# A change to a kernel

A Trainium2 kernel in raw Bass. Each change is traced through the code before it is run; then its result is given, and at the end why.

## The inputs

From the reference program:

~~~python
kernel_name = 'mk_rec_standalone_d1_rec_r8_14d24b'
~~~

The reference program's inputs, by name, type and shape:

~~~text
r_history_ids: int32 [512, 200]
r_history_mask: bool [512, 200]
r_target_ids: int32 [512]
L0_rec_emb: float32 [12500, 64]
L0_rec_W1a: float32 [256, 128]
L0_rec_b1a: float32 [128]
L0_rec_W2a: float32 [128, 1]
L0_rec_b2a: float32 [1]
L0_rec_W1p: float32 [256, 128]
L0_rec_b1p: float32 [128]
L0_rec_W2p: float32 [128, 1]
L0_rec_b2p: float32 [1]
~~~

## The kernel

This version passes the check below.

~~~python
from contextlib import ExitStack
import concourse.bass as bass
from concourse import mybir
F32 = mybir.dt.float32
I32 = mybir.dt.int32
U32 = mybir.dt.uint32
ALU = mybir.AluOpType
ACT = mybir.ActivationFunctionType
AX = mybir.AxisListType
P = 128
CHUNK = 8
HALF = 4
RING = 5
BLOCK = RING * CHUNK
NEG_MASK = -3e38
NEG_START = -1e37
def din_attention(nc, ids, mask, target, emb, w1a, b1a, w2a, b2a, w1p, b1p, w2p, b2p, out):
    B, T = ids.shape
    V, D = emb.shape
    H = w1a.shape[1]
    G = B // P
    N = T // BLOCK
    assert B == G * P and T == N * BLOCK and 2 * D == P and H == P
    with ExitStack() as ctx:
        def sb(name, shape, dt=F32):
            return ctx.enter_context(nc.sbuf_tensor(name, shape, dt))
        def psum(name, shape):
            return ctx.enter_context(nc.psum_tensor(name, shape, F32))
        def sem(name):
            return ctx.enter_context(nc.semaphore(name))
        raw_ids = sb("raw_ids", [P, G, T], I32)
        wrap = sb("wrap", [P, G * T])
        row_idx = sb("row_idx", [P, G * T + BLOCK], U32)
        raw_target = sb("raw_target", [P, G], I32)
        wrap_target = sb("wrap_target", [P, G])
        target_idx = sb("target_idx", [P, G], U32)
        mask_u8 = sb("mask_u8", [P, G, T], mybir.dt.uint8)
        neg_bias = sb("neg_bias", [P, G * T])
        ident = sb("ident", [P, P])
        w_feat = sb("w_feat", [P, H])
        w_diff = sb("w_diff", [D, H])
        w_target = sb("w_target", [D, H])
        wp_feat = sb("wp_feat", [P, H])
        wp_diff = sb("wp_diff", [D, H])
        wp_target = sb("wp_target", [D, H])
        w2a_sb = sb("w2a_sb", [H, 1])
        w2p_sb = sb("w2p_sb", [H, 1])
        b1a_sb = sb("b1a_sb", [H, 1])
        b1p_sb = sb("b1p_sb", [H, 1])
        b2a_sb = sb("b2a_sb", [P, 1])
        b2p_sb = sb("b2p_sb", [1, 1])
        t_rows = sb("t_rows", [P, G, D])
        t_cols = sb("t_cols", [D, G, P])
        c_row = sb("c_row", [H, G, P])
        idx = sb("idx", [P, BLOCK], U32)
        hist = sb("hist", [P, RING, CHUNK + 1, 2, D])
        neg_score = sb("neg_score", [P, RING, CHUNK + 1])
        prob = sb("prob", [P, RING, CHUNK + 1])
        count = sb("count", [P, RING, CHUNK + 1])
        prob_sum = sb("prob_sum", [P, CHUNK + 1])
        weighted = sb("weighted", [P, CHUNK + 1, D])
        feat = sb("feat", [P, 2, HALF, P])
        hidden = sb("hidden", [H, 2, HALF, P])
        relu = sb("relu", [H, 2, HALF, P])
        denom = sb("denom", [P, 1])
        inv = sb("inv", [P, 1])
        user = sb("user", [P, 2, D])
        user_feat = sb("user_feat", [P, P])
        user_relu = sb("user_relu", [H, P])
        logits = sb("logits", [1, B])
        ps_h = psum("ps_h", [P, 2, HALF, P])
        ps_hidden = psum("ps_hidden", [H, 2, HALF, P])
        ps_score = psum("ps_score", [P, 2, 512])
        ps_misc = psum("ps_misc", [P, 512])
        ps_pred = psum("ps_pred", [P, 512])
        ids_in, target_in, mask_in = sem("ids_in"), sem("target_in"), sem("mask_in")
        weights_in, out_stored = sem("weights_in"), sem("out_stored")
        zeroed, ident_ready = sem("zeroed"), sem("ident_ready")
        target_clamp, ids_clamp, mask_step = sem("target_clamp"), sem("ids_clamp"), sem("mask_step")
        target_idx_ready, targets_gathered = sem("target_idx_ready"), sem("targets_gathered")
        weights_folded, targets_transposed = sem("weights_folded"), sem("targets_transposed")
        t_cols_ready, c_row_product = sem("t_cols_ready"), sem("c_row_product")
        c_row_ready, constants_ready, state_reset = sem("c_row_ready"), sem("constants_ready"), sem("state_reset")
        idx_staged, chunk_begun = sem("idx_staged"), sem("chunk_begun")
        gathered = [sem(f"gathered{s}") for s in range(RING)]
        product_ready = sem("product_ready")
        h_transposed, feat_ready, hidden_product = sem("h_transposed"), sem("feat_ready"), sem("hidden_product")
        hidden_ready, relu_ready, scores_ready = sem("hidden_ready"), sem("relu_ready"), sem("scores_ready")
        neg_score_ready, max_ready, probs_ready = sem("neg_score_ready"), sem("max_ready"), sem("probs_ready")
        weighted_ready, sums_ready, denom_ready = sem("weighted_ready"), sem("sums_ready"), sem("denom_ready")
        user_ready, user_transposed, user_feat_ready = sem("user_ready"), sem("user_transposed"), sem("user_feat_ready")
        pred_product, pred_relu_ready, logit_product = sem("pred_product"), sem("pred_relu_ready"), sem("logit_product")
        logits_ready = sem("logits_ready")
        WEIGHT_LOADS = 14
        block = ctx.enter_context(nc.Block())
        @block.sync
        def _(sp):
            sp.dma_start(raw_target[:, :], target).then_inc(target_in, 16)
            sp.dma_start(raw_ids[:, :, :], ids.rearrange("(g p) t -> p g t", p=P)).then_inc(ids_in, 16)
            sp.dma_start(mask_u8[:, :, :], mask.rearrange("(g p) t -> p g t", p=P)).then_inc(mask_in, 16)
            for w1, feat_w, diff_w, target_w in ((w1a, w_feat, w_diff, w_target),
                                                 (w1p, wp_feat, wp_diff, wp_target)):
                sp.dma_start(feat_w[0:D, :], w1[0:D, :]).then_inc(weights_in, 16)
                sp.dma_start(target_w[:, :], w1[D:2 * D, :]).then_inc(weights_in, 16)
                sp.dma_start(diff_w[:, :], w1[2 * D:3 * D, :]).then_inc(weights_in, 16)
                sp.dma_start(feat_w[D:2 * D, :], w1[3 * D:4 * D, :]).then_inc(weights_in, 16)
            sp.dma_start(w2a_sb[:, :], w2a).then_inc(weights_in, 16)
            sp.dma_start(w2p_sb[:, :], w2p).then_inc(weights_in, 16)
            sp.dma_start(b1a_sb[:, :], b1a.rearrange("(h a) -> h a", a=1)).then_inc(weights_in, 16)
            sp.dma_start(b1p_sb[:, :], b1p.rearrange("(h a) -> h a", a=1)).then_inc(weights_in, 16)
            sp.dma_start(b2a_sb[:, :], b2a.rearrange("(h a) -> h a", a=1).broadcast_to([P, 1])).then_inc(weights_in, 16)
            sp.dma_start(b2p_sb[:, :], b2p.rearrange("(h a) -> h a", a=1)).then_inc(weights_in, 16)
            sp.wait_ge(logits_ready, G)
            sp.dma_start(out.rearrange("(a b) -> a b", a=1), logits[:, :]).then_inc(out_stored, 16)
            sp.wait_ge(out_stored, 16)
        @block.gpsimd
        def _(pool):
            nc.gpsimd.memset(ident[:, :], 0.0).then_inc(zeroed, 1)
            pool.wait_ge(zeroed, 1)
            nc.gpsimd.affine_select(out=ident[:, :], in_=ident[:, :], compare_op=ALU.not_equal, fill=1.0,
                                    base=0, pattern=[[-1, P]], channel_multiplier=1).then_inc(ident_ready, 1)
            pool.wait_ge(target_idx_ready, 1)
            for g in range(G):
                pool.indirect_dma_start(t_rows[:, g, :], None, emb,
                                        bass.IndirectOffsetOnAxis(target_idx[:, g:g + 1], 0)
                                        ).then_inc(targets_gathered, 16)
            with pool.Fori(0, G * N) as n:
                for s in range(RING):
                    pool.wait_ge(idx_staged, n * RING + (s + 1))
                    pool.sem_inc(chunk_begun)
                    for j in range(CHUNK):
                        col = s * CHUNK + j
                        pool.indirect_dma_start(hist[:, s, j, 0, :], None, emb,
                                                bass.IndirectOffsetOnAxis(idx[:, col:col + 1], 0)
                                                ).then_inc(gathered[s], 16)
        @block.tensor
        def _(pe):
            pe.wait_ge(ident_ready, 1)
            pe.wait_ge(targets_gathered, 16 * G)
            for g in range(G):
                last = nc.tensor.transpose(ps_misc[0:D, g * P:(g + 1) * P], t_rows[:, g, :], ident[:, :])
            last.then_inc(targets_transposed, 1)
            pe.wait_ge(weights_folded, 4)
            pe.wait_ge(t_cols_ready, 1)
            nc.tensor.matmul(ps_pred[:, :], w_target[:, :], t_cols[:, :, :].rearrange("d g p -> d (g p)"),
                             start=True, stop=True).then_inc(c_row_product, 1)
            pe.wait_ge(c_row_ready, 1)
            with pe.Fori(0, G) as g:
                with pe.Fori(0, N) as i:
                    n = g * N + i
                    first = n * (2 * RING)
                    for step in range(2 * RING + 2):
                        if 1 <= step <= 2 * RING:
                            half = (step - 1) % 2
                            pe.wait_ge(feat_ready, first + step)
                            if step >= 3:
                                pe.wait_ge(hidden_ready, first + (step - 2))
                            nc.tensor.matmul(ps_hidden[:, half, :, :].rearrange("h a b -> h (a b)"), w_feat[:, :],
                                             feat[:, half, :, :].rearrange("f a b -> f (a b)"),
                                             start=True, stop=True).then_inc(hidden_product, 1)
                        if step >= 2:
                            s, half = (step - 2) // 2, step % 2
                            pe.wait_ge(relu_ready, first + (step - 1))
                            if half == 0 and s >= 1:
                                pe.wait_ge(neg_score_ready, n * RING + s)
                            for j in range(HALF):
                                col = s * CHUNK + half * HALF + j
                                last = nc.tensor.matmul(ps_score[:, s % 2, col:col + 1], relu[:, half, j, :],
                                                        w2a_sb[:, :], start=True, stop=True)
                            last.then_inc(scores_ready, 1)
                        if step < 2 * RING:
                            s, half = step // 2, step % 2
                            if half == 0:
                                pe.wait_ge(gathered[s], (n + 1) * (16 * CHUNK))
                                pe.wait_ge(product_ready, n * RING + (s + 1))
                            if step >= 2:
                                pe.wait_ge(feat_ready, first + (step - 1))
                            for j in range(HALF):
                                last = nc.tensor.transpose(
                                    ps_h[:, half, j, :],
                                    hist[:, s, half * HALF + j, :, :].rearrange("p a d -> p (a d)"), ident[:, :])
                            last.then_inc(h_transposed, 1)
                pe.wait_ge(user_ready, (g + 1) * 2)
                nc.tensor.transpose(ps_misc[:, 0:P], user[:, :, :].rearrange("p a d -> p (a d)"), ident[:, :]
                                    ).then_inc(user_transposed, 1)
                nc.tensor.matmul(ps_pred[:, 0:P], wp_target[:, :],
                                 t_cols[:, bass.ds(g, 1), :].rearrange("d a p -> d (a p)"), start=True, stop=False)
                pe.wait_ge(user_feat_ready, g + 1)
                nc.tensor.matmul(ps_pred[:, 0:P], wp_feat[:, :], user_feat[:, :],
                                 start=False, stop=True).then_inc(pred_product, 1)
                pe.wait_ge(pred_relu_ready, g + 1)
                nc.tensor.matmul(ps_misc[0:1, P:2 * P], w2p_sb[:, :], user_relu[:, :],
                                 start=True, stop=True).then_inc(logit_product, 1)
        @block.scalar
        def _(act):
            act.wait_ge(c_row_product, 1)
            act.wait_ge(weights_in, 16 * WEIGHT_LOADS)
            nc.scalar.activation(c_row[:, :, :].rearrange("h g p -> h (g p)"), ps_pred[:, :], ACT.Identity,
                                 bias=b1a_sb[:, 0:1]).then_inc(c_row_ready, 1)
            with act.Fori(0, G) as g:
                with act.Fori(0, N) as i:
                    n = g * N + i
                    first = n * (2 * RING)
                    def relus(q):
                        act.wait_ge(hidden_ready, first + (q + 1))
                        if q >= 2:
                            act.wait_ge(scores_ready, first + (q - 1))
                        nc.scalar.activation(relu[:, q % 2, :, :], hidden[:, q % 2, :, :], ACT.Relu
                                             ).then_inc(relu_ready, 1)
                    def probs(s):
                        act.wait_ge(max_ready, n * RING + (s + 1))
                        nc.scalar.activation(prob[:, s, :], neg_score[:, s, :], ACT.Exp, scale=-1.0,
                                             bias=neg_score[:, (s + 1) % RING, CHUNK:CHUNK + 1]
                                             ).then_inc(probs_ready, 1)
                    def features(q):
                        act.wait_ge(h_transposed, first + (q + 1))
                        if q >= 2:
                            act.wait_ge(hidden_product, first + (q - 1))
                        nc.scalar.copy(feat[:, q % 2, :, :], ps_h[:, q % 2, :, :]).then_inc(feat_ready, 1)
                    for step in range(2 * RING + 2):
                        if 1 <= step <= 2 * RING:
                            relus(step - 1)
                        if step < 2 * RING:
                            features(step)
                        if step >= 3 and step % 2 == 1:
                            probs((step - 3) // 2)
                act.wait_ge(user_transposed, g + 1)
                nc.scalar.copy(user_feat[:, :], ps_misc[:, 0:P]).then_inc(user_feat_ready, 1)
                act.wait_ge(pred_product, g + 1)
                nc.scalar.activation(user_relu[:, :], ps_pred[:, 0:P], ACT.Relu,
                                     bias=b1p_sb[:, 0:1]).then_inc(pred_relu_ready, 1)
                act.wait_ge(logit_product, g + 1)
                nc.scalar.activation(logits[0:1, bass.ds(g * P, P)], ps_misc[0:1, P:2 * P], ACT.Identity,
                                     bias=b2p_sb[0:1, 0:1]).then_inc(logits_ready, 1)
        @block.vector
        def _(dve):
            def clamp(raw, wrapped, done, steps, before):
                nc.vector.tensor_scalar(wrapped, raw, 0, V, ALU.is_lt, ALU.mult).then_inc(steps, 1)
                dve.wait_ge(steps, before + 1)
                nc.vector.tensor_tensor(wrapped, wrapped, raw, ALU.add).then_inc(steps, 1)
                dve.wait_ge(steps, before + 2)
                return nc.vector.tensor_scalar(done, wrapped, 0, V - 1, ALU.max, ALU.min)
            dve.wait_ge(target_in, 16)
            clamp(raw_target[:, :], wrap_target[:, :], target_idx[:, :], target_clamp, 0
                  ).then_inc(target_idx_ready, 1)
            dve.wait_ge(ids_in, 16)
            flat_ids = raw_ids[:, :, :].rearrange("p g t -> p (g t)")
            clamp(flat_ids[:, 0:BLOCK], wrap[:, 0:BLOCK], row_idx[:, 0:BLOCK], ids_clamp, 0).then_inc(ids_clamp, 1)
            dve.wait_ge(ids_clamp, 3)
            nc.vector.tensor_copy(idx[:, :], row_idx[:, 0:BLOCK]).then_inc(idx_staged, RING)
            clamp(flat_ids[:, BLOCK:], wrap[:, BLOCK:], row_idx[:, BLOCK:G * T], ids_clamp, 3).then_inc(ids_clamp, 1)
            nc.vector.memset(row_idx[:, G * T:], 0).then_inc(ids_clamp, 1)
            dve.wait_ge(ids_clamp, 7)
            dve.wait_ge(weights_in, 16 * WEIGHT_LOADS)
            for feat_w, diff_w, target_w in ((w_feat, w_diff, w_target), (wp_feat, wp_diff, wp_target)):
                nc.vector.tensor_tensor(feat_w[0:D, :], feat_w[0:D, :], diff_w[:, :], ALU.add
                                        ).then_inc(weights_folded, 1)
                nc.vector.tensor_tensor(target_w[:, :], target_w[:, :], diff_w[:, :], ALU.subtract
                                        ).then_inc(weights_folded, 1)
            dve.wait_ge(mask_in, 16)
            nc.vector.tensor_scalar(neg_bias[:, :], mask_u8[:, :, :].rearrange("p g t -> p (g t)"),
                                    NEG_MASK, -NEG_MASK, ALU.mult, ALU.add).then_inc(mask_step, 1)
            dve.wait_ge(mask_step, 1)
            nc.vector.tensor_scalar(neg_bias[:, :], neg_bias[:, :], b2a_sb[:, 0:1], None, ALU.subtract
                                    ).then_inc(mask_step, 1)
            dve.wait_ge(mask_step, 2)
            nc.vector.memset(count[:, :, :], 1.0).then_inc(constants_ready, 1)
            dve.wait_ge(targets_transposed, 1)
            nc.vector.tensor_copy(t_cols[:, :, :].rearrange("d g p -> d (g p)"), ps_misc[0:D, :]
                                  ).then_inc(t_cols_ready, 1)
            dve.wait_ge(constants_ready, 1)
            dve.wait_ge(c_row_ready, 1)
            with dve.Fori(0, G) as g:
                nc.vector.memset(hist[:, 0, CHUNK, 0, :], 0.0).then_inc(state_reset, 1)
                nc.vector.memset(count[:, 0, CHUNK:CHUNK + 1], 0.0).then_inc(state_reset, 1)
                nc.vector.memset(neg_score[:, 0, CHUNK:CHUNK + 1], -NEG_START).then_inc(state_reset, 1)
                with dve.Fori(0, N) as i:
                    n = g * N + i
                    first = n * (2 * RING)
                    chunks = n * RING
                    def products(s):
                        dve.wait_ge(gathered[s], (n + 1) * (16 * CHUNK))
                        nc.vector.tensor_tensor(hist[:, s, 0:CHUNK, 1, :], hist[:, s, 0:CHUNK, 0, :],
                                                t_rows[:, bass.ds(g, 1), :].broadcast_to([P, CHUNK, D]),
                                                ALU.mult).then_inc(product_ready, 1)
                    def hidden_sum(q):
                        dve.wait_ge(hidden_product, first + (q + 1))
                        if q >= 2:
                            dve.wait_ge(relu_ready, first + (q - 1))
                        nc.vector.tensor_tensor(hidden[:, q % 2, :, :], ps_hidden[:, q % 2, :, :],
                                                c_row[:, bass.ds(g, 1), :].broadcast_to([H, HALF, P]), ALU.add).then_inc(hidden_ready, 1)
                    def maximum(s):
                        if s == 0:
                            dve.wait_ge(state_reset, (g + 1) * 3)
                        dve.wait_ge(scores_ready, first + (2 * s + 2))
                        nc.vector.scalar_tensor_tensor(
                            out=neg_score[:, s, 0:CHUNK], in0=ps_score[:, s % 2, s * CHUNK:(s + 1) * CHUNK],
                            scalar=-1.0, in1=neg_bias[:, bass.ds(n * BLOCK + s * CHUNK, CHUNK)],
                            op0=ALU.mult, op1=ALU.add).then_inc(neg_score_ready, 1)
                        dve.wait_ge(neg_score_ready, chunks + (s + 1))
                        nc.vector.tensor_reduce(neg_score[:, (s + 1) % RING, CHUNK:CHUNK + 1], neg_score[:, s, :],
                                                AX.X, ALU.min).then_inc(max_ready, 1)
                    def running_sums(s):
                        dve.wait_ge(probs_ready, chunks + (s + 1))
                        nc.vector.tensor_tensor(weighted[:, :, :], hist[:, s, :, 0, :],
                                                prob[:, s, :].unsqueeze(2).broadcast_to([P, CHUNK + 1, D]), ALU.mult
                                                ).then_inc(weighted_ready, 1)
                        nc.vector.tensor_tensor_reduce(
                            out=prob_sum[:, :], in0=prob[:, s, :], in1=count[:, s, :], scale=1.0, scalar=0.0,
                            op0=ALU.mult, op1=ALU.add,
                            accum_out=count[:, (s + 1) % RING, CHUNK:CHUNK + 1]).then_inc(sums_ready, 1)
                        dve.wait_ge(weighted_ready, chunks + (s + 1))
                        nc.vector.tensor_reduce(hist[:, (s + 1) % RING, CHUNK, 0, :],
                                                weighted[:, :, :].rearrange("p j d -> p d j"),
                                                AX.X, ALU.add).then_inc(sums_ready, 1)
                        nc.vector.tensor_copy(idx[:, s * CHUNK:(s + 1) * CHUNK],
                                              row_idx[:, bass.ds((n + 1) * BLOCK + s * CHUNK, CHUNK)]
                                              ).then_inc(idx_staged, 1)
                        dve.wait_ge(sums_ready, (chunks + (s + 1)) * 2)
                    for step in range(2 * RING + 2):
                        if step < 2 * RING and step % 2 == 0:
                            products(step // 2)
                        if 1 <= step <= 2 * RING:
                            hidden_sum(step - 1)
                        if step >= 3 and step % 2 == 1:
                            maximum((step - 3) // 2)
                            running_sums((step - 3) // 2)
                nc.vector.tensor_scalar(denom[:, :], count[:, 0, CHUNK:CHUNK + 1], 1e-8, None, ALU.max
                                        ).then_inc(denom_ready, 1)
                dve.wait_ge(denom_ready, g * 2 + 1)
                nc.vector.reciprocal(inv[:, :], denom[:, :]).then_inc(denom_ready, 1)
                dve.wait_ge(denom_ready, g * 2 + 2)
                nc.vector.tensor_scalar(user[:, 0, :], hist[:, 0, CHUNK, 0, :], inv[:, 0:1], None, ALU.mult
                                        ).then_inc(user_ready, 1)
                dve.wait_ge(user_ready, g * 2 + 1)
                nc.vector.tensor_tensor(user[:, 1, :], user[:, 0, :],
                                        t_rows[:, bass.ds(g, 1), :].rearrange("p a d -> p (a d)"), ALU.mult
                                        ).then_inc(user_ready, 1)
def kernel(**inputs):
    import numpy as np
    import concourse.bacc as bacc
    from concourse import mybir as mb
    from concourse.bass_utils import run_bass_kernel_spmd
    nc = bacc.Bacc("TRN2", target_bir_lowering=False, num_devices=1)
    order = ["r_history_ids", "r_history_mask", "r_target_ids", "L0_rec_emb", "L0_rec_W1a", "L0_rec_b1a",
             "L0_rec_W2a", "L0_rec_b2a", "L0_rec_W1p", "L0_rec_b1p", "L0_rec_W2p", "L0_rec_b2p"]
    arrays, args = {}, []
    for name in order:
        a = np.ascontiguousarray(inputs[name])
        if name == "r_target_ids":
            a = np.ascontiguousarray(a.reshape(-1, P).T)
        arrays[name] = a
        args.append(nc.dram_tensor(name, a.shape, mb.dt.from_np(a.dtype), kind="ExternalInput").ap())
    out = nc.dram_tensor("logits_out", (inputs["r_target_ids"].shape[0],), mb.dt.float32,
                         kind="ExternalOutput").ap()
    din_attention(nc, *args, out)
    r = run_bass_kernel_spmd(nc, [arrays], core_ids=[0])
    return r.results[0]["logits_out"]
~~~

## The check

Each version is built for the chip and then run in the instruction-level simulator with its race detector on. The run must end, and the outputs must be finite and agree with the reference within bounds. A version can fail by a data race, a semaphore race, a deadlock, NaN or inf, wrong values, a read of memory that it has not written, or a refusal by the build. The simulator fills memory that was never written with NaN and refuses most reads of bytes that still belong to an earlier tile. The race detector takes semaphore waits and drains, with what follows from them, as order. Queue order serves between TensorE's matmuls and transposes, except in the row-tile case below; on another engine it does not order a compute instruction's write after an earlier compute instruction's read, whatever the distance. It also counts as data races, when nothing orders them, two engines on one PSUM bank and 32-partition quadrant, reads included; two matmuls from different row tiles of one tiling mode into one bank and quadrant; and two Pool instructions in which different Q7 cores both read or both write the same 16 partitions, the cores being counted from each operand's start partition. A wait on an engine's compute instruction covers its earlier compute instructions. Most reads of SBUF or PSUM bytes last written under another tensor's name are refused, padding included.

## Change 1, to the kernel above

~~~diff
--- before.py
+++ after.py
@@ -43,15 +43,15 @@
         wp_feat = sb("wp_feat", [P, H])
         wp_diff = sb("wp_diff", [D, H])
         wp_target = sb("wp_target", [D, H])
-        w2a_sb = sb("w2a_sb", [H, 1])
+        w2a_row = sb("w2a_row", [P, H])
         w2p_sb = sb("w2p_sb", [H, 1])
-        b1a_sb = sb("b1a_sb", [H, 1])
+        b1a_row = sb("b1a_row", [P, H])
         b1p_sb = sb("b1p_sb", [H, 1])
         b2a_sb = sb("b2a_sb", [P, 1])
         b2p_sb = sb("b2p_sb", [1, 1])
         t_rows = sb("t_rows", [P, G, D])
         t_cols = sb("t_cols", [D, G, P])
-        c_row = sb("c_row", [H, G, P])
+        c_row = sb("c_row", [P, G, H])
         idx = sb("idx", [P, BLOCK], U32)
         hist = sb("hist", [P, RING, CHUNK + 1, 2, D])
         neg_score = sb("neg_score", [P, RING, CHUNK + 1])
@@ -60,8 +60,9 @@
         prob_sum = sb("prob_sum", [P, CHUNK + 1])
         weighted = sb("weighted", [P, CHUNK + 1, D])
         feat = sb("feat", [P, 2, HALF, P])
-        hidden = sb("hidden", [H, 2, HALF, P])
-        relu = sb("relu", [H, 2, HALF, P])
+        hidden = sb("hidden", [P, 2, HALF, H])
+        relu_w2 = sb("relu_w2", [P, CHUNK, H])
+        neg_dot = sb("neg_dot", [P, RING, CHUNK])
         denom = sb("denom", [P, 1])
         inv = sb("inv", [P, 1])
         user = sb("user", [P, 2, D])
@@ -69,8 +70,7 @@
         user_relu = sb("user_relu", [H, P])
         logits = sb("logits", [1, B])
         ps_h = psum("ps_h", [P, 2, HALF, P])
-        ps_hidden = psum("ps_hidden", [H, 2, HALF, P])
-        ps_score = psum("ps_score", [P, 2, 512])
+        ps_hidden = psum("ps_hidden", [P, 2, HALF, H])
         ps_misc = psum("ps_misc", [P, 512])
         ps_pred = psum("ps_pred", [P, 512])
         ids_in, target_in, mask_in = sem("ids_in"), sem("target_in"), sem("mask_in")
@@ -85,7 +85,7 @@
         gathered = [sem(f"gathered{s}") for s in range(RING)]
         product_ready = sem("product_ready")
         h_transposed, feat_ready, hidden_product = sem("h_transposed"), sem("feat_ready"), sem("hidden_product")
-        hidden_ready, relu_ready, scores_ready = sem("hidden_ready"), sem("relu_ready"), sem("scores_ready")
+        hidden_ready, dots_ready, w2a_negated = sem("hidden_ready"), sem("dots_ready"), sem("w2a_negated")
         neg_score_ready, max_ready, probs_ready = sem("neg_score_ready"), sem("max_ready"), sem("probs_ready")
         weighted_ready, sums_ready, denom_ready = sem("weighted_ready"), sem("sums_ready"), sem("denom_ready")
         user_ready, user_transposed, user_feat_ready = sem("user_ready"), sem("user_transposed"), sem("user_feat_ready")
@@ -104,9 +104,10 @@
                 sp.dma_start(target_w[:, :], w1[D:2 * D, :]).then_inc(weights_in, 16)
                 sp.dma_start(diff_w[:, :], w1[2 * D:3 * D, :]).then_inc(weights_in, 16)
                 sp.dma_start(feat_w[D:2 * D, :], w1[3 * D:4 * D, :]).then_inc(weights_in, 16)
-            sp.dma_start(w2a_sb[:, :], w2a).then_inc(weights_in, 16)
+            sp.dma_start(w2a_row[:, :], w2a.rearrange("h a -> a h").broadcast_to([P, H])).then_inc(weights_in, 16)
             sp.dma_start(w2p_sb[:, :], w2p).then_inc(weights_in, 16)
-            sp.dma_start(b1a_sb[:, :], b1a.rearrange("(h a) -> h a", a=1)).then_inc(weights_in, 16)
+            sp.dma_start(b1a_row[:, :], b1a.rearrange("(a h) -> a h", a=1).broadcast_to([P, H])
+                         ).then_inc(weights_in, 16)
             sp.dma_start(b1p_sb[:, :], b1p.rearrange("(h a) -> h a", a=1)).then_inc(weights_in, 16)
             sp.dma_start(b2a_sb[:, :], b2a.rearrange("(h a) -> h a", a=1).broadcast_to([P, 1])).then_inc(weights_in, 16)
             sp.dma_start(b2p_sb[:, :], b2p.rearrange("(h a) -> h a", a=1)).then_inc(weights_in, 16)
@@ -142,32 +143,25 @@
             last.then_inc(targets_transposed, 1)
             pe.wait_ge(weights_folded, 4)
             pe.wait_ge(t_cols_ready, 1)
-            nc.tensor.matmul(ps_pred[:, :], w_target[:, :], t_cols[:, :, :].rearrange("d g p -> d (g p)"),
-                             start=True, stop=True).then_inc(c_row_product, 1)
+            for g in range(G):
+                last = nc.tensor.matmul(ps_pred[:, g * H:(g + 1) * H], t_cols[:, g, :], w_target[:, :],
+                                        start=True, stop=True)
+            last.then_inc(c_row_product, 1)
             pe.wait_ge(c_row_ready, 1)
             with pe.Fori(0, G) as g:
                 with pe.Fori(0, N) as i:
                     n = g * N + i
                     first = n * (2 * RING)
-                    for step in range(2 * RING + 2):
-                        if 1 <= step <= 2 * RING:
+                    for step in range(2 * RING + 1):
+                        if step >= 1:
                             half = (step - 1) % 2
                             pe.wait_ge(feat_ready, first + step)
                             if step >= 3:
                                 pe.wait_ge(hidden_ready, first + (step - 2))
-                            nc.tensor.matmul(ps_hidden[:, half, :, :].rearrange("h a b -> h (a b)"), w_feat[:, :],
-                                             feat[:, half, :, :].rearrange("f a b -> f (a b)"),
-                                             start=True, stop=True).then_inc(hidden_product, 1)
-                        if step >= 2:
-                            s, half = (step - 2) // 2, step % 2
-                            pe.wait_ge(relu_ready, first + (step - 1))
-                            if half == 0 and s >= 1:
-                                pe.wait_ge(neg_score_ready, n * RING + s)
                             for j in range(HALF):
-                                col = s * CHUNK + half * HALF + j
-                                last = nc.tensor.matmul(ps_score[:, s % 2, col:col + 1], relu[:, half, j, :],
-                                                        w2a_sb[:, :], start=True, stop=True)
-                            last.then_inc(scores_ready, 1)
+                                last = nc.tensor.matmul(ps_hidden[:, half, j, :], feat[:, half, j, :], w_feat[:, :],
+                                                        start=True, stop=True)
+                            last.then_inc(hidden_product, 1)
                         if step < 2 * RING:
                             s, half = step // 2, step % 2
                             if half == 0:
@@ -193,20 +187,10 @@
                                  start=True, stop=True).then_inc(logit_product, 1)
         @block.scalar
         def _(act):
-            act.wait_ge(c_row_product, 1)
-            act.wait_ge(weights_in, 16 * WEIGHT_LOADS)
-            nc.scalar.activation(c_row[:, :, :].rearrange("h g p -> h (g p)"), ps_pred[:, :], ACT.Identity,
-                                 bias=b1a_sb[:, 0:1]).then_inc(c_row_ready, 1)
             with act.Fori(0, G) as g:
                 with act.Fori(0, N) as i:
                     n = g * N + i
                     first = n * (2 * RING)
-                    def relus(q):
-                        act.wait_ge(hidden_ready, first + (q + 1))
-                        if q >= 2:
-                            act.wait_ge(scores_ready, first + (q - 1))
-                        nc.scalar.activation(relu[:, q % 2, :, :], hidden[:, q % 2, :, :], ACT.Relu
-                                             ).then_inc(relu_ready, 1)
                     def probs(s):
                         act.wait_ge(max_ready, n * RING + (s + 1))
                         nc.scalar.activation(prob[:, s, :], neg_score[:, s, :], ACT.Exp, scale=-1.0,
@@ -217,13 +201,10 @@
                         if q >= 2:
                             act.wait_ge(hidden_product, first + (q - 1))
                         nc.scalar.copy(feat[:, q % 2, :, :], ps_h[:, q % 2, :, :]).then_inc(feat_ready, 1)
-                    for step in range(2 * RING + 2):
-                        if 1 <= step <= 2 * RING:
-                            relus(step - 1)
-                        if step < 2 * RING:
-                            features(step)
-                        if step >= 3 and step % 2 == 1:
-                            probs((step - 3) // 2)
+                    for s in range(RING):
+                        features(2 * s)
+                        features(2 * s + 1)
+                        probs(s)
                 act.wait_ge(user_transposed, g + 1)
                 nc.scalar.copy(user_feat[:, :], ps_misc[:, 0:P]).then_inc(user_feat_ready, 1)
                 act.wait_ge(pred_product, g + 1)
@@ -257,6 +238,7 @@
                                         ).then_inc(weights_folded, 1)
                 nc.vector.tensor_tensor(target_w[:, :], target_w[:, :], diff_w[:, :], ALU.subtract
                                         ).then_inc(weights_folded, 1)
+            nc.vector.tensor_scalar(w2a_row[:, :], w2a_row[:, :], -1.0, None, ALU.mult).then_inc(w2a_negated, 1)
             dve.wait_ge(mask_in, 16)
             nc.vector.tensor_scalar(neg_bias[:, :], mask_u8[:, :, :].rearrange("p g t -> p (g t)"),
                                     NEG_MASK, -NEG_MASK, ALU.mult, ALU.add).then_inc(mask_step, 1)
@@ -269,7 +251,12 @@
             nc.vector.tensor_copy(t_cols[:, :, :].rearrange("d g p -> d (g p)"), ps_misc[0:D, :]
                                   ).then_inc(t_cols_ready, 1)
             dve.wait_ge(constants_ready, 1)
+            dve.wait_ge(c_row_product, 1)
+            nc.vector.tensor_tensor(c_row[:, :, :], ps_pred[:, :].rearrange("p (g h) -> p g h", g=G),
+                                    b1a_row[:, :].unsqueeze(1).broadcast_to([P, G, H]), ALU.add
+                                    ).then_inc(c_row_ready, 1)
             dve.wait_ge(c_row_ready, 1)
+            dve.wait_ge(w2a_negated, 1)
             with dve.Fori(0, G) as g:
                 nc.vector.memset(hist[:, 0, CHUNK, 0, :], 0.0).then_inc(state_reset, 1)
                 nc.vector.memset(count[:, 0, CHUNK:CHUNK + 1], 0.0).then_inc(state_reset, 1)
@@ -283,20 +270,26 @@
                         nc.vector.tensor_tensor(hist[:, s, 0:CHUNK, 1, :], hist[:, s, 0:CHUNK, 0, :],
                                                 t_rows[:, bass.ds(g, 1), :].broadcast_to([P, CHUNK, D]),
                                                 ALU.mult).then_inc(product_ready, 1)
-                    def hidden_sum(q):
+                    def half_scores(q):
+                        half, slot = q % 2, q * HALF % CHUNK
                         dve.wait_ge(hidden_product, first + (q + 1))
-                        if q >= 2:
-                            dve.wait_ge(relu_ready, first + (q - 1))
-                        nc.vector.tensor_tensor(hidden[:, q % 2, :, :], ps_hidden[:, q % 2, :, :],
-                                                c_row[:, bass.ds(g, 1), :].broadcast_to([H, HALF, P]), ALU.add).then_inc(hidden_ready, 1)
+                        nc.vector.tensor_tensor(hidden[:, half, :, :], ps_hidden[:, half, :, :],
+                                                c_row[:, bass.ds(g, 1), :].broadcast_to([P, HALF, H]), ALU.add
+                                                ).then_inc(hidden_ready, 1)
+                        dve.wait_ge(hidden_ready, first + (q + 1))
+                        for j in range(HALF):
+                            last = nc.vector.scalar_tensor_tensor(
+                                out=relu_w2[:, slot + j, :], in0=hidden[:, half, j, :], scalar=0.0,
+                                in1=w2a_row[:, :], op0=ALU.max, op1=ALU.mult,
+                                accum_out=neg_dot[:, q // 2, slot + j:slot + j + 1])
+                        last.then_inc(dots_ready, 1)
                     def maximum(s):
                         if s == 0:
                             dve.wait_ge(state_reset, (g + 1) * 3)
-                        dve.wait_ge(scores_ready, first + (2 * s + 2))
-                        nc.vector.scalar_tensor_tensor(
-                            out=neg_score[:, s, 0:CHUNK], in0=ps_score[:, s % 2, s * CHUNK:(s + 1) * CHUNK],
-                            scalar=-1.0, in1=neg_bias[:, bass.ds(n * BLOCK + s * CHUNK, CHUNK)],
-                            op0=ALU.mult, op1=ALU.add).then_inc(neg_score_ready, 1)
+                        dve.wait_ge(dots_ready, first + (2 * s + 2))
+                        nc.vector.tensor_tensor(neg_score[:, s, 0:CHUNK], neg_dot[:, s, :],
+                                                neg_bias[:, bass.ds(n * BLOCK + s * CHUNK, CHUNK)], ALU.add
+                                                ).then_inc(neg_score_ready, 1)
                         dve.wait_ge(neg_score_ready, chunks + (s + 1))
                         nc.vector.tensor_reduce(neg_score[:, (s + 1) % RING, CHUNK:CHUNK + 1], neg_score[:, s, :],
                                                 AX.X, ALU.min).then_inc(max_ready, 1)
@@ -317,14 +310,12 @@
                                               row_idx[:, bass.ds((n + 1) * BLOCK + s * CHUNK, CHUNK)]
                                               ).then_inc(idx_staged, 1)
                         dve.wait_ge(sums_ready, (chunks + (s + 1)) * 2)
-                    for step in range(2 * RING + 2):
-                        if step < 2 * RING and step % 2 == 0:
-                            products(step // 2)
-                        if 1 <= step <= 2 * RING:
-                            hidden_sum(step - 1)
-                        if step >= 3 and step % 2 == 1:
-                            maximum((step - 3) // 2)
-                            running_sums((step - 3) // 2)
+                    for s in range(RING):
+                        products(s)
+                        half_scores(2 * s)
+                        half_scores(2 * s + 1)
+                        maximum(s)
+                        running_sums(s)
                 nc.vector.tensor_scalar(denom[:, :], count[:, 0, CHUNK:CHUNK + 1], 1e-8, None, ALU.max
                                         ).then_inc(denom_ready, 1)
                 dve.wait_ge(denom_ready, g * 2 + 1)
~~~

### Trace

1. Hunks in order.
 - Tensors: `w2a_sb` and `b1a_sb` become `[P, H]` rows; `c_row` and `hidden` become users by H; `relu` goes; `relu_w2` and `neg_dot` arrive.
 - PSUM: `ps_score` goes; `ps_hidden` is relabelled.
 - Semaphores: `relu_ready` and `scores_ready` go; `dots_ready` and `w2a_negated` arrive.
 - SP: two broadcast loads.
 - PE: `c_row` product per g; hidden product as four matmuls; score matmuls removed; 11 steps.
 - ACT: `c_row` activation, its two waits and `relus` removed; order is features, features, probs.
 - DVE: negation of `w2a_row`; `c_row` add from `ps_pred`; `half_scores`; a new `maximum` body; order per s is products, two halves, maximum, sums.

2. Loads. `w2a.rearrange("h a -> a h")` gives [1, H] with unit step, broadcast to 128 partitions on the DRAM source. `b1a` becomes [1, H], likewise broadcast. Each destination element is named once. The load count is still 8 + 6 = 14, matching `WEIGHT_LOADS`. The Trainium skill allows a repeating source.

3. Space. `relu` held 2*4*128*4 = 4096 bytes and `relu_w2` holds 8*128*4 = 4096. The rows add about 1 KiB and `neg_dot` 160 bytes. PSUM falls from eight banks to six: two for `ps_h`, two for `ps_hidden`, one each for the others.

4. `c_row`. `ps_pred[:, :]` is 512 wide and was filled by G*P columns, so G = 4. Each matmul has lhsT `t_cols[:, g, :]` [64, 128] and rhs `w_target` [64, 128], giving users by H at columns g*128. All four are single products, so each start flag clearing the bank's bits harms no sum. DVE waits `c_row_product` 1, reads one PSUM and one SBUF input, and writes [P, 4, 128]. It has already waited `weights_in` 224 for `b1a_row`. PE waits `c_row_ready` before anything else touches `ps_pred`.

5. ACT lost its `weights_in` wait. Are `b1p_sb` and `b2p_sb` still ordered? `user_relu` follows `act.wait_ge(pred_product, g + 1)`; PE incremented that after `weights_folded` 4, and DVE incremented those after `weights_in` 224. The chain of waits orders both loads before both biases.

6. Product layout. `ps_h` holds features by users. `matmul(ps_hidden[:, half, j, :], feat[:, half, j, :], w_feat)` gives users by H. Adding `c_row[:, g]` broadcast over HALF gives the pre-activation. `max 0`, times `-w2a`, summed over H is minus the score. The old line computed -1 * score + `neg_bias`; the new add gives the same sum, so signs agree. `accum_out` is expected to carry the sum of the output; the Trainium skill says an accumulator output is a main instruction and an accumulator read, but does not say which reduction this builder call picks. The printed lines show no other reading.

7. First trips for progress, n = 0. DVE products(0) gives `product_ready` 1. PE step 0 transposes q0; ACT features(0) gives `feat_ready` 1. PE step 1 multiplies q0 (`hidden_product` 1), then transposes q1. DVE does half 0, while ACT does features(1). PE step 2 multiplies q1 on `feat_ready` 2, giving `hidden_product` 2, before it stops on `product_ready` 2. DVE half_scores(1) therefore proceeds, `dots_ready` reaches 2, `maximum(0)` gives `max_ready` 1, and ACT probs(0) runs. DVE finishes the sums and issues products(1), which releases PE. No cycle.

8. Middle, s = 2. PE step 4 multiplies q3 on `feat_ready` 4 and `hidden_ready` 2, then waits `product_ready` 3. DVE needs `hidden_product` 4, which came first. ACT features(4) waits `h_transposed` 5 and `hidden_product` 3, both reachable. Last: step 10 multiplies q9 on `feat_ready` 10 and `hidden_ready` 8, and all ten halves are counted. There is no transpose at step 10.

9. Iteration seam. Can q0 of n+1 overwrite `ps_hidden` bank 0 while DVE reads q8? Step 1 has no `hidden_ready` wait, but step 0 waited `product_ready` n*5+6, whose DVE instruction follows both q8 and q9 adds. A wait covers the engine's earlier ones, so banks 0 and 1 are both free. `feat` halves are guarded at the seam by `h_transposed`, which follows matmul q9 on PE.

10. Write after read on DVE. The add of q writes `hidden[:, q % 2]`, which the dots of q-2 read. Queue order does not serve. `maximum(s)` waits `dots_ready` first + 2s + 2, which covers both halves before q = 2s+2. For n = 1, q0 follows `maximum(4)`'s wait for 10. The same wait covers rewrites of `relu_w2` slots 0-3 and 4-7. `slot` is 0 for even q and 4 for odd q.

11. Read after write. Dots wait `hidden_ready` first+q+1; the add in `maximum` waits both halves' dots. The first three dots of a half have no increment, but the last covers them. `neg_dot[:, s]` is rewritten one iteration later, after `neg_score_ready`. `w2a_row` is read after `w2a_negated` 1; its in-place negation follows the load wait. All eight columns of a `neg_dot` slot are written before being read.

12. Did a removed wait protect the gathers? Pool may rewrite `hist[:, s]` once `idx_staged` rises. That copy follows DVE's waits on `hidden_product` 2s+2, so PE's transposes of the slot are complete, and on `weighted_ready`, so DVE's read is complete. `idx` itself is free since `gathered[s]` was waited.

13. Group end. ACT's logits read of `ps_misc` at g precedes its later feature copies, and PE waits `feat_ready` before the next transpose into `ps_misc`. `ps_pred` is guarded by `pred_relu_ready`. `prob[:, s]` is rewritten only after `max_ready`, past DVE's `sums_ready` wait.

14. Weighing. No race, cycle or unwritten read follows. The riskiest new access is the DVE rewrite of `hidden`, closed by `dve.wait_ge(dots_ready, first + (2 * s + 2))`. The residual doubt is the accumulator form of `scalar_tensor_tensor`. The forecast is a pass.

Verdict before the run: it passes the check (chance of passing: 86 in 100).

### Result

The version passed the check.

## Why change 1 passed

A near version deadlocked:

~~~text
DeadlockException: Deadlock detected!
simulate(): machine quiescent with 9 timeline(s) still parked — deadlock:
  Core 0: ACT waits for PE, PE waits for DVE, DVE waits for ACT.
  The program has branches, so an instruction said to be still to come may never run.
  Core 0: ACT is stuck at I-474 (EventSemaphore, just before kernel.py:203): h_transposed (Sem127) is 2 and must be >= 3. PE I-283 (Matmult, kernel.py:173) adds 1 on each pass of its loop, and PE is stuck in that loop at I-308; 9 more instructions would add to it.
[cut]
~~~

From that version to this one:

~~~diff
--- before.py
+++ after.py
@@ -202,9 +202,8 @@
                             act.wait_ge(hidden_product, first + (q - 1))
                         nc.scalar.copy(feat[:, q % 2, :, :], ps_h[:, q % 2, :, :]).then_inc(feat_ready, 1)
-                    for q in range(2 * RING):
-                        features(q)
-                        if q % 2 == 1 and q >= 3:
-                            probs((q - 3) // 2)
-                    probs(RING - 1)
+                    for s in range(RING):
+                        features(2 * s)
+                        features(2 * s + 1)
+                        probs(s)
                 act.wait_ge(user_transposed, g + 1)
                 nc.scalar.copy(user_feat[:, :], ps_misc[:, 0:P]).then_inc(user_feat_ready, 1)
~~~

The easiest place to break was the three-engine order within a chunk. DVE now runs `products(s)`, both `half_scores`, `maximum(s)` and `running_sums(s)` before `products(s + 1)`, so `product_ready` reaches n*5+s+2 only after `dve.wait_ge(probs_ready, chunks + (s + 1))`. PE needs that `product_ready` before it transposes half 2s+2. So ACT must issue `probs(s)` before `features(2 * s + 2)`, and the passing loop does so by calling `probs(s)` right after `features(2 * s + 1)`.

The near version ran `features(q)` with `probs((q - 3) // 2)` only from q = 3, so `probs(0)` stood behind `features(2)` and `features(3)`. The message shows ACT stuck with `h_transposed` at 2, needing 3, which is the wait of `features(2)` at n = 0. By the code, PE then waits for `product_ready` 2 (likely its parked wait), DVE waits for `probs_ready` 1, and ACT never reaches `probs(0)`.

The rule comes from the code: each engine runs its own stream in order, and a wait blocks what follows it. The kernel before this change kept the same late `probs`, but its DVE issued `products(1)` at step 2, before `maximum(0)` and `running_sums(0)` at step 3, so PE was not held back.

The trace in hindsight. Steps 7 and 8 decided it. Step 7 follows `max_ready` 1 to `probs(0)` and then `products(1)`, "which releases PE", the same cycle that the near version closes. Step 10 closes the `hidden` rewrite by the `dots_ready` wait.

Recounted: 14 loads, 4096 bytes for each of `relu` and `relu_w2`, eight PSUM banks down to six, `product_ready` n*5+6 at the seam.

Step 6 rested on a guess, that `accum_out` of `scalar_tensor_tensor` carries the sum of the output. The passing comparison with the reference settles that for the simulator; a chip run is not run.

To carry over. When a software pipeline across engines is shortened on one engine, check for each chunk that every other engine issues what that engine now waits for before its own first wait on the next chunk's work. Here that means `probs(s)` before `features(2 * s + 2)`.
